# attend(): score tiles cut into six pieces, with new bank, wait and turn bookkeeping across the PE, ACT and SP queues

A Trainium2 kernel in raw Bass, reviewed for correctness before it was run.

## The reference

~~~python
import numpy as np
import jax
import jax.numpy as jnp
def _softmax(x, axis=-1):
    return jax.nn.softmax(x, axis=axis)
def _gelu(x):
    return jax.nn.gelu(x, approximate=True)
def _silu(x):
    return jax.nn.silu(x)
def _sigmoid(x):
    return jax.nn.sigmoid(x)
def _layernorm(x, axis=-1, eps=1e-05):
    m = jnp.mean(x, axis=axis, keepdims=True)
    v = jnp.var(x, axis=axis, keepdims=True)
    return (x - m) / jnp.sqrt(v + eps)
def _scatter_add(tgt, idx, src, axis=0):
    return tgt.at[idx].add(src)
def _segment_sum(src, seg, n):
    return jax.ops.segment_sum(src, seg, n)
kernel_name = 'mk_prb_d1_jaxref_r4_c99b77'
def setup_inputs(seed: int=0):
    np.random.seed(seed)
    _w = jnp.asarray
    def _L0_attn_setup():
        import jax, jax.numpy as jnp
        import numpy as np
        HIDDEN = 256
        HEADS = 16
        HEAD_DIM = HIDDEN // HEADS
        SCALE = HEAD_DIM ** (-0.5)
        key = jax.random.key(seed)
        ks = jax.random.split(key, 9)
        init = 1.0 / np.sqrt(HIDDEN)
        hidden_states = jax.random.normal(ks[0], (8, 256, HIDDEN), dtype=jnp.float32)
        def lin(k):
            kw, kb = jax.random.split(k)
            W = jax.random.uniform(kw, (HIDDEN, HIDDEN), jnp.float32, -init, init)
            b = jax.random.uniform(kb, (HIDDEN,), jnp.float32, -init, init)
            return (W, b)
        Wq, bq = lin(ks[1])
        Wk, bk = lin(ks[2])
        Wv, bv = lin(ks[3])
        Wo, bo = lin(ks[4])
        return {'hidden_states': hidden_states, 'Wq': Wq, 'bq': bq, 'Wk': Wk, 'bk': bk, 'Wv': Wv, 'bv': bv, 'Wo': Wo, 'bo': bo}
    _L0_attn_in = _L0_attn_setup()
    def _L0_ffn_setup():
        import jax, jax.numpy as jnp
        import numpy as np
        N_EXPERTS = 16
        TOPK = 2
        CAPACITY_FACTOR = 1.0
        EPS_GATE = 1e-06
        LN_EPS = 1e-05
        key = jax.random.key(seed)
        ks = jax.random.split(key, 8)
        B, S, D, F, E = (4, 512, 256, 1024, N_EXPERTS)
        Fp = F // E
        s = 0.02
        return {'x': jax.random.normal(ks[0], (B, S, D), dtype=jnp.float32), 'wg': s * jax.random.normal(ks[1], (D, E), dtype=jnp.float32), 'bg': jnp.zeros((E,), dtype=jnp.float32), 'w1': s * jax.random.normal(ks[2], (E, D, Fp), dtype=jnp.float32), 'b1': jnp.zeros((E, Fp), dtype=jnp.float32), 'w2': s * jax.random.normal(ks[3], (E, Fp, D), dtype=jnp.float32), 'b2': jnp.zeros((E, D), dtype=jnp.float32), 'gamma': jnp.ones((D,), dtype=jnp.float32), 'beta': jnp.zeros((D,), dtype=jnp.float32)}
    _L0_ffn_in = _L0_ffn_setup()
    _d = {'L0_attn_hidden_states': _L0_attn_in['hidden_states'], 'L0_attn_Wq': _L0_attn_in['Wq'], 'L0_attn_bq': _L0_attn_in['bq'], 'L0_attn_Wk': _L0_attn_in['Wk'], 'L0_attn_bk': _L0_attn_in['bk'], 'L0_attn_Wv': _L0_attn_in['Wv'], 'L0_attn_bv': _L0_attn_in['bv'], 'L0_attn_Wo': _L0_attn_in['Wo'], 'L0_attn_bo': _L0_attn_in['bo'], 'L0_ffn_wg': _L0_ffn_in['wg'], 'L0_ffn_bg': _L0_ffn_in['bg'], 'L0_ffn_w1': _L0_ffn_in['w1'], 'L0_ffn_b1': _L0_ffn_in['b1'], 'L0_ffn_w2': _L0_ffn_in['w2'], 'L0_ffn_b2': _L0_ffn_in['b2'], 'L0_ffn_gamma': _L0_ffn_in['gamma'], 'L0_ffn_beta': _L0_ffn_in['beta']}
    _x0 = _d['L0_attn_hidden_states']
    _d['L0_attn_hidden_states'] = jax.random.normal(jax.random.fold_in(jax.random.key(seed), 1), (4, 2048, 256), dtype=_x0.dtype)
    del _x0
    return _d
def reference(L0_attn_hidden_states, L0_attn_Wq, L0_attn_bq, L0_attn_Wk, L0_attn_bk, L0_attn_Wv, L0_attn_bv, L0_attn_Wo, L0_attn_bo, L0_ffn_wg, L0_ffn_bg, L0_ffn_w1, L0_ffn_b1, L0_ffn_w2, L0_ffn_b2, L0_ffn_gamma, L0_ffn_beta):
    def _L0_attn_ref(hidden_states, Wq, bq, Wk, bk, Wv, bv, Wo, bo):
        import jax, jax.numpy as jnp
        import numpy as np
        HIDDEN = 256
        HEADS = 16
        HEAD_DIM = HIDDEN // HEADS
        SCALE = HEAD_DIM ** (-0.5)
        b, s, d = hidden_states.shape
        q = (hidden_states @ Wq.T + bq).reshape(b, s, HEADS, HEAD_DIM)
        k = (hidden_states @ Wk.T + bk).reshape(b, s, HEADS, HEAD_DIM)
        v = (hidden_states @ Wv.T + bv).reshape(b, s, HEADS, HEAD_DIM)
        q = q * SCALE
        scores = jnp.einsum('bqhd,bkhd->bhqk', q, k)
        probs = jax.nn.softmax(scores.astype(jnp.float32), axis=-1).astype(scores.dtype)
        out = jnp.einsum('bhqk,bkhd->bqhd', probs, v).reshape(b, s, d)
        return out @ Wo.T + bo
    def _L0_ffn_ref(x, wg, bg, w1, b1, w2, b2, gamma, beta):
        import jax, jax.numpy as jnp
        import numpy as np
        N_EXPERTS = 16
        TOPK = 2
        CAPACITY_FACTOR = 1.0
        EPS_GATE = 1e-06
        LN_EPS = 1e-05
        B, S, D = x.shape
        E = wg.shape[1]
        capacity = int(CAPACITY_FACTOR * B)
        scores = jax.nn.softmax(x @ wg + bg, axis=-1)
        _, top_i = jax.lax.top_k(scores, TOPK)
        mask = jax.nn.one_hot(top_i, E, dtype=scores.dtype).sum(-2)
        masked = scores * mask
        denom = masked.sum(0, keepdims=True) + EPS_GATE
        route = masked / denom * capacity
        route_e = jnp.transpose(route, (2, 0, 1))
        max_len = S // 2
        _, seq_ids = jax.lax.top_k(route_e, max_len)
        seq_ids = jnp.sort(seq_ids, axis=-1)
        b_idx = jnp.arange(B)[None, :, None]
        xg = x[b_idx, seq_ids]
        h = jnp.einsum('ebld,edf->eblf', xg, w1) + b1[:, None, None, :]
        h = jax.nn.gelu(h, approximate=False)
        out = jnp.einsum('eblf,efd->ebld', h, w2) + b2[:, None, None, :]
        outs = jnp.zeros_like(x).at[b_idx, seq_ids].add(out)
        z = x + outs
        mu = z.mean(-1, keepdims=True)
        var = ((z - mu) ** 2).mean(-1, keepdims=True)
        return (z - mu) / jnp.sqrt(var + LN_EPS) * gamma + beta
    x = L0_attn_hidden_states
    xn = _layernorm(x, axis=-1)
    x = x + _L0_attn_ref(xn, L0_attn_Wq, L0_attn_bq, L0_attn_Wk, L0_attn_bk, L0_attn_Wv, L0_attn_bv, L0_attn_Wo, L0_attn_bo) + _L0_ffn_ref(xn, L0_ffn_wg, L0_ffn_bg, L0_ffn_w1, L0_ffn_b1, L0_ffn_w2, L0_ffn_b2, L0_ffn_gamma, L0_ffn_beta)
    return x
_drawn_inputs = setup_inputs
def setup_inputs(seed=0):
    import zlib
    import numpy as np
    out = dict(_drawn_inputs(seed))
    spreads = {'L0_ffn_bg': (0.0, 0.757),
     'L0_ffn_b1': (0.0, 2.0),
     'L0_ffn_b2': (0.0, 0.321),
     'L0_ffn_gamma': (1.0, 0.6),
     'L0_ffn_beta': (0.0, 0.8)}
    factors = {'L0_attn_Wq': 8.0,
     'L0_attn_bq': 8.0,
     'L0_attn_Wk': 8.0,
     'L0_attn_bk': 64.0,
     'L0_attn_Wv': 8.0,
     'L0_attn_bv': 5.15,
     'L0_attn_Wo': 4.423,
     'L0_attn_bo': 17.111,
     'L0_ffn_wg': 4.862,
     'L0_ffn_w1': 7.169,
     'L0_ffn_w2': 3.164}
    for name, (base, spread) in spreads.items():
        noise = np.random.default_rng([zlib.crc32(name.encode()), seed]).standard_normal(out[name].shape)
        drawn = base * np.exp(spread * noise) if base else spread * noise
        out[name] = jnp.asarray(drawn.astype(out[name].dtype))
    for name, factor in factors.items():
        out[name] = (out[name] * factor).astype(out[name].dtype)
    return out
~~~

## The kernel before

This version passed the check below.

Parts that the change does not touch are left out, as marked.

~~~python
from contextlib import ExitStack
import concourse.bass as bass
from concourse import mybir
from concourse.alu_op_type import AluOpType as ALU
F32 = mybir.dt.float32
BF16 = mybir.dt.bfloat16
I32 = mybir.dt.int32
F32R = mybir.dt.float32r
RING = 4
ACT = mybir.ActivationFunctionType
AX = mybir.AxisListType
ds = bass.ds
P = 128
B, S, D = 4, 2048, 256
H = 16
HD = D // H
E, F = 16, 64
TOPK_TOKENS = S // 2
TOKENS = B * S
TILES = TOKENS // P
BLK = 512
TPB = BLK // P
NBLK = TOKENS // BLK
BPS = S // BLK
ST = S // P
KC = D // P
EP = E // 2
HEADS = B * H
EPS_LN, EPS_GATE = 1e-5, 1e-6
SCALE = float(HD) ** -0.5
PARTS = 3
FEAT = 3 * HD
LOWER, UPPER = 0, 64
SHIFT = 2
VW = 32
# ... lines 36 to 45 left out
def build(nc, x, wqT, wkT, wvT, woT, bq, bk, bv, bo, wg, bg, w1, b1, w2, b2, gamma, beta, out):
    top = ExitStack()
    with top:
        def sb(name, shape, dt=F32, ctx=top):
            return ctx.enter_context(nc.sbuf_tensor(name, shape, dt))
        def ps(name, shape, ctx):
            return ctx.enter_context(nc.psum_tensor(name, shape, F32))
        def sem(name):
            return top.enter_context(nc.semaphore(name))
        q_parts = nc.dram_tensor("q_parts", [2, B * D, S], F32).ap()
        k_parts = nc.dram_tensor("k_parts", [2, B * D, S], F32).ap()
        att_dram = nc.dram_tensor("att_dram", [HEADS, P, BLK], F32).ap()
        mask_b = nc.dram_tensor("mask_b", [B * E, S], BF16).ap()
        inverse_dram = nc.dram_tensor("inverse_dram", [HEADS * BPS, PARTS, BLK], BF16).ap()
# ... lines 60 to 103 left out
def norm(nc, sem, sb, ps, t):
# ... lines 105 to 139 left out
    with nc.Block() as block:
# ... lines 141 to 152 left out
        def _(dve):
            dve.sem_inc(xn_done, 2)
            dve.sem_inc(taken, TPB)
            dve.sem_inc(logits_taken, 1)
            def statistics(blk, i, u):
                dve.wait_ge(x_loaded[u], i * 16 + 16)
# ... lines 159 to 191 left out
            with dve.Fori(0, (NBLK - 4) // 2) as i:
                for k in range(2):
                    turn = i * 2 + 1 + k
                    take(turn - 1)
                    scale(turn + 2, 1 - k)
                    statistics(turn + 3, i + 2, k)
            dve.wait_ge(later_in, 16 * len(later))
            dve.tensor_tensor(t["shift_bc"][:, :], t["shift_bc"][:, :], bo_bc[:, :], ALU.add)
            dve.tensor_scalar(t["bqs_col"][:, :], t["bq_col"][:, :], SCALE, None, ALU.mult)
            take(NBLK - 4)
            scale(NBLK - 1, 1)
# ... lines 203 to 205 left out
        def _(pool):
# ... lines 207 to 209 left out
            pool.affine_select(out=t["ident"][:, :], in_=t["ident"][:, :], compare_op=ALU.not_equal,
                               fill=1.0, base=0, pattern=[[-1, P]], channel_multiplier=1).then_inc(ident_made, 1)
            pool.sem_inc(rstd_done, 2)
            with pool.Fori(0, NBLK // 2) as i:
                for u in range(2):
                    blk = i * 2 + u
                    wait_apart(pool, mv_done, blk + 1, t["passed"][2])
                    pool.tensor_scalar(var[u][:, :], mv[u][:, :, 1], EPS_LN, None, ALU.add).then_inc(pool_chain, 1)
                    pool.tensor_copy(stats[:, ds(blk * TPB, TPB), 0], mv[u][:, :, 0])
                    pool.wait_ge(pool_chain, blk + 1)
# ... lines 220 to 229 left out
        def _(act):
# ... lines 231 to 234 left out
            act.activation(t["warm"][:, :], t["ident"][:, 0:1], ACT.Copy)
            act.sem_inc(ps_freed, 2)
            with act.Fori(0, NBLK // 2) as i:
                for u in range(2):
# ... lines 239 to 247 left out
        def _(pe):
            pe.sem_inc(transposed, 2)
            pe.sem_inc(projected, 2 * TPB)
            def transpose(blk, u):
                pe.wait_ge(xn_done, blk + 3)
# ... lines 253 to 277 left out
def project(nc, sem, sb, ps, t):
    M = 2 * KC
# ... lines 280 to 286 left out
    targets = [t["q_parts"], t["q_parts"], t["k_parts"], t["k_parts"]]
    scored = sem("p_scored")
    rounded = sem("p_rounded")
    split = sem("p_split")
    stored = [sem(f"p_stored{m}") for m in range(M)]
    shifted, exped = sem("p_shifted"), sem("p_exped")
    routed, route_t = sem("p_routed"), sem("p_route_t")
    masked, mask_stored = sem("p_masked"), sem("p_mask_stored")
# ... lines 295 to 301 left out
    order = sb("order", [P, E])
    denom = sb("denom", [P, ST, E])
    gt = sb("gt", [B * E, S])
    junk = gt[:, 0:S // 2].bitcast(BF16)
# ... lines 306 to 308 left out
    TOP = 30
# ... lines 310 to 317 left out
    with nc.Block() as block:
        @block.tensor
        def _(pe):
            def chunks(lo, hi):
                with pe.Fori(lo, hi) as blk:
                    for m in range(M):
                        pe.wait_ge(rounded, blk * M + m + 1)
                        for c in range(KC):
                            half = m % KC
                            ins = pe.matmul(qk_ps[m][:, :], weights[m][:, c, half * P:(half + 1) * P],
                                            t["tok_all"][:, ds(blk, 1), c * BLK:(c + 1) * BLK].rearrange("p n s -> p (n s)"),
                                            start=(c == 0), stop=(c == KC - 1))
                        ins.then_inc(scored, 1)
            chunks(0, NBLK // 4)
            pe.wait_ge(routed, 1)
            for s in range(ST):
                ins = pe.transpose(route_ps[:, s * P:(s + 1) * P], tmp[:, s * B:(s + 1) * B, :].rearrange("p b e -> p (b e)"),
                                   t["ident"][:, :])
# ... lines 336 to 338 left out
        def _(act):
            act.sem_inc(rounded, M)
            act.wait_ge(shifted, 1)
            act.activation(ex[:, :, :], lg[:, :, :], ACT.Exp).then_inc(exped, 1)
            with act.Fori(0, NBLK) as blk:
                for m in range(M):
                    act.wait_ge(scored, blk * M + m + 1)
                    act.wait_ge(split, blk * M + m + 1)
                    act.activation(f32s[m][:, :], qk_ps[m][:, :], ACT.Identity, bias=biases[m][:, m % KC:m % KC + 1], scale=scales[m])
# ... lines 348 to 354 left out
        def _(pool):
            pool.sem_inc(split, M)
            pool.iota(order_i[:, :], pattern=[[-1, E]], base=E, channel_multiplier=0)
            pool.iota(power_i[:, :], pattern=[[-1, TOP + 1]], base=127 + TOP, channel_multiplier=0).then_inc(ordered, 1)
# ... lines 359 to 363 left out
        def _(sp):
            for m in range(M):
                sp.sem_inc(stored[m], 16)
            def store(blk, m):
                row = (blk // BPS) * D + (m % KC) * P
# ... lines 369 to 377 left out
        def _(dve):
# ... lines 379 to 381 left out
            dve.tensor_tensor(lg[:, :, :], lg[:, :, :], wide(red), ALU.subtract).then_inc(shifted, 1)
            dve.wait_ge(exped, 1)
            do(dve.tensor_reduce(red[:, :], ex[:, :, :], AX.X, ALU.add))
            do(dve.reciprocal(red[:, :], red[:, :]))
            do(dve.tensor_tensor(ex[:, :, :], ex[:, :, :], wide(red), ALU.mult))
            dve.wait_ge(ordered, 1)
            do(dve.tensor_copy(order[:, :], order_i[:, :]))
            do(dve.tensor_scalar(power[:, :].bitcast(I32), power_i[:, :], 23, None, ALU.logical_shift_left))
            do(dve.tensor_copy(bits[:, :], power[:, :]))
            order_bc = order[:, :].unsqueeze(1).broadcast_to([P, TILES, E])
# ... lines 392 to 405 left out
            for b in range(2, B):
                do(dve.tensor_tensor(denom[:, :, :], denom[:, :, :], by_batch[:, b], ALU.add))
            do(dve.tensor_scalar(denom[:, :, :], denom[:, :, :], EPS_GATE, None, ALU.add))
            do(dve.reciprocal(denom[:, :, :], denom[:, :, :]))
            routes = tmp[:, :, :].rearrange("p (s b) e -> p b s e", b=B)
# ... lines 411 to 414 left out
            do(dve.tensor_copy(upper, route_ps[:, :].bitcast(BF16).rearrange("p (n two) -> p n two", two=2)[:, :, 1]))
            def try_bit(step, k, weights, last=False):
                step(dve.tensor_scalar(junk, weights, cand[:, :].bitcast(F32), None, ALU.is_ge, ALU.add,
                                       accum_out=count[:, :]))
                step(dve.tensor_scalar(drop[:, :], count[:, :], TOPK_TOKENS - 0.5, power[:, ds(k, 1)], ALU.is_lt, ALU.mult))
                if last:
                    step(dve.tensor_tensor(cand[:, :], cand[:, :], drop[:, :], ALU.bitwise_xor))
                else:
                    step(dve.scalar_tensor_tensor(cand[:, :], cand[:, :], drop[:, :], bits[:, ds(k + 1, 1)],
                                                  ALU.bitwise_xor, ALU.bitwise_or))
            STEP, UNROLL = 3, 3
            UPPER = TOP - 15
            for begin, weights in ((0, upper), (UPPER, route_ps[:, :])):
                with dve.Fori(begin // UNROLL, (begin + UPPER) // UNROLL) as i:
                    step = Chain(dve, loop_chain, i * (STEP * UNROLL))
                    for j in range(UNROLL):
                        try_bit(step, i * UNROLL + j, weights)
            try_bit(do, TOP, route_ps[:, :], last=True)
            bound = cand[:, :].bitcast(F32)
            do(dve.tensor_scalar(gt[:, :], route_ps[:, :], bound, None, ALU.is_gt, ALU.add, accum_out=count[:, :]))
            do(dve.tensor_scalar(need[:, :], count[:, :], -1.0, float(TOPK_TOKENS), ALU.mult, ALU.add))
            do(dve.tensor_scalar(eq[:, :], route_ps[:, :], bound, None, ALU.is_equal))
            do(dve.tensor_tensor_scan(cum[:, :], eq[:, :], eq[:, :], 0.0, ALU.add, ALU.max))
            do(dve.scalar_tensor_tensor(eq[:, :], cum[:, :], need[:, :], eq[:, :], ALU.is_le, ALU.mult))
            do(dve.tensor_tensor(gt[:, :], gt[:, :], eq[:, :], ALU.add))
            dve.tensor_copy(mask16, gt[:, :]).then_inc(masked, 1)
def experts(nc, sem, sb, ps, t):
    QTR = EP // 4
# ... lines 443 to 462 left out
    AHEAD = 2
    def xn(blk):
        return tok_all[:, ds(blk, 1), :].rearrange("p n s -> p (n s)")
    flat = lambda a: a[:, :, :].rearrange("p k d -> p (k d)")
    w1_cols = [slice(q * 2 * P, (q + 1) * 2 * P) for q in range(4)]
# ... lines 468 to 490 left out
    with nc.Block() as block:
        @block.sync
        def _(sp):
# ... lines 494 to 514 left out
            tokens(0)
            def step(blk, following=True):
                for q in range(4):
                    if q < 2 or following:
                        sp.wait_ge(gated, blk * EP + (q + 1) * QTR)
                        masks(blk + q // 2, (q + 2) % 4)
                    if q == 1 and not (isinstance(blk, int) and blk == 0):
                        sp.wait_ge(based, blk + 2)
                        tokens(blk)
# ... lines 524 to 528 left out
        def _(pe):
            pe.sem_inc(used, 2)
            def hide(blk, u, e):
                n = blk * EP + e
# ... lines 533 to 537 left out
                for c in range(KC):
                    col = slice(c * BLK, (c + 1) * BLK)
                    hi, lo = xn_hi[u][:, col], xn_lo[u][:, col]
                    for k, (w, v) in enumerate(((w1_hi[:, c, pair], hi), (w1_hi[:, c, pair], lo), (w1_lo[:, c, pair], hi))):
                        ins = pe.matmul(h_ps[e % 2][:, :], w, v, start=(c == 0 and k == 0), stop=(c == KC - 1 and k == 2))
                ins.then_inc(hidden, 1)
            def unhide(blk, u, e):
                pe.wait_ge(piece_split, 5 + e // 4)
                pe.wait_ge(split, blk * EP + e + 3)
                for k in range(TPB):
# ... lines 548 to 550 left out
                    for m, (v, w) in enumerate(((hi, w2_hi), (hi, w2_lo), (lo, w2_hi))):
                        ins = pe.matmul(o_ps[k], v, w[:, e, :], start=(e == 0 and m == 0), stop=False)
                ins.then_inc(used, 1)
            def block_step(blk, u, following=True):
                for e in range(EP):
                    if e + AHEAD < EP:
# ... lines 557 to 561 left out
                for k in range(TPB):
                    pe.matmul(o_ps[k], mask_rows[:, k * P:(k + 1) * P], t["b2_rows"][:, :],
                              start=False, stop=True).then_inc(summed, 1)
            for e in range(AHEAD):
                hide(0, 0, e)
# ... lines 567 to 572 left out
        def _(act):
            act.activation(t["warm"][:, :], t["ident"][:, 0:1], ACT.Gelu)
            act.sem_inc(gelu, 2)
            act.sem_inc(split, 2)
            def round_xn(blk, u):
                act.activation(xn_hi[u][:, :], xn(blk), ACT.Copy).then_inc(xn_rounded, 1)
            def hidden_units(blk, e):
# ... lines 580 to 585 left out
                act.activation(g_hi[e % 2][:, :], g[e % 2][:, :], ACT.Copy).then_inc(rounded, 1)
            def block_step(blk, u, following=True):
                for e in range(EP):
                    hidden_units(blk, e)
                    if following and e == 1:
                        act.wait_ge(hidden, blk * EP)
                        round_xn(blk + 1, 1 - u)
# ... lines 593 to 605 left out
        def _(dve):
            dve.sem_inc(z_done, TPB)
            def gate(blk, e):
                q = e // QTR
# ... lines 610 to 644 left out
            def split_xn(blk, u):
                dve.wait_ge(xn_rounded, blk + 1)
                dve.tensor_tensor(xn_lo[u][:, :], xn(blk), xn_hi[u][:, :].bitcast(F32), ALU.subtract).then_inc(xn_split, 1)
            def gates(blk, u, last=True, following=True):
                for e in range(EP):
                    gate(blk, e)
                    if last and e == AHEAD - 1:
                        add_sum(blk - 1)
                        statistics(blk - 1)
                    if last and e == AHEAD:
                        scale(blk - 1)
                    if last and e == AHEAD + 1:
                        times_gamma(blk - 1)
                    if following and e == AHEAD + 2:
                        split_xn(blk + 1, 1 - u)
                    if e == EP - 1:
# ... lines 661 to 667 left out
            dve.wait_ge(piece_split, 6)
            gates(0, 0, last=False)
            with dve.Fori(0, NBLK // 2 - 1) as i:
                for u in range(2):
# ... lines 672 to 678 left out
        def _(pool):
            pool.sem_inc(based, 2)
            def split_units(blk, e):
                n = blk * EP + e
                pool.wait_ge(rounded, n + 1)
                pool.tensor_tensor(g_lo[e % 2][:, :], g[e % 2][:, :], g_hi[e % 2][:, :].bitcast(F32), ALU.subtract).then_inc(split, 1)
            def invert(blk):
                chain = Chain(pool, pool_chain, blk)
                wait_apart(pool, mv_done, blk + 1, t["passed"][2])
                chain(pool.tensor_scalar(var[:, :], mv[:, :, 1], EPS_LN, None, ALU.add))
                pool.tensor_tensor(rstd[:, :], var[:, :], t["minus_half"][:, :], ALU.pow).then_inc(rstd_done, 1)
            def finish(blk):
                pool.wait_ge(shifted, blk + 1)
                pool.wait_ge(scaled, blk + 1)
                pool.tensor_tensor(tok_all[:, ds(blk, 1), :].rearrange("p n (k d) -> p (n k) d", k=TPB),
                                   z[:, :, :], x_in[:, :, :], ALU.add).then_inc(based, 1)
            def block_step(blk, last=True):
                for e in range(EP):
                    split_units(blk, e)
                    if last and e == AHEAD - 1:
                        invert(blk - 1)
                    if last and e == AHEAD + 1:
                        finish(blk - 1)
            block_step(0, last=False)
            with pool.Fori(1, NBLK) as blk:
                block_step(blk)
            invert(NBLK - 1)
            finish(NBLK - 1)
def attend(nc, sem, sb, ps, t):
    R = 3
    U = 6
    QB = S // BLK
    PAIRS = ST * 2
    EARLY = 10
    TURN_AT, TURN_AFTER = 13, 1
    LAG = 2
    SLOTS = ST * QB + 1
    LOADS = 4
    ROUNDS = (HEADS - 4) // U
    q_feat = [sb(f"q_feat{r}", [P, S], F32R) for r in range(2)]
    k_feat = [sb(f"k_feat{r}", [P, S], F32R) for r in range(2)]
    prob = [sb(f"prob{r}", [P, S]) for r in range(R)]
    v_head = [sb(f"v_head{r}", [P, ST, VW]) for r in range(R)]
    att = [sb(f"att{r}", [P, BLK]) for r in range(2)]
    half_max = [sb(f"half_max{r}", [P, ST, 2]) for r in range(R)]
    row_max = [sb(f"row_max{r}", [P, ST]) for r in range(R)]
    shift = sb("shift", [P, SHIFT, ST], F32R)
    shift_t = sb("shift_t", [SHIFT * ST, P], F32R)
    s_ps = [ps(f"s_ps{r}", [P, BLK]) for r in range(R)]
    m_ps = [ps(f"m_ps{r}", [P, 2 * BLK]) for r in range(2)]
    a_ps = ps("a_ps", [P, BLK])
    LOW, UP = slice(LOWER, LOWER + FEAT), slice(UPPER, UPPER + FEAT + SHIFT)
    SHIFT_ROWS = slice(UPPER + FEAT, UPPER + FEAT + SHIFT)
    fed_low = [sem(f"a_fed_low{r}") for r in range(2)]
    fed_up = [sem(f"a_fed_up{r}") for r in range(2)]
    piece = sem("a_piece")
    maxed = sem("a_maxed")
    row_maxed = sem("a_row_maxed")
    shift_rounded = sem("a_shift_rounded")
    shift_done = sem("a_shift")
    shift_in = sem("a_shift_in")
    scored = sem("a_scored")
    exped = sem("a_exped")
    weighed = sem("a_weighed")
    v_ready = sem("a_v_ready")
    att_read = sem("a_att_read")
    att_out = [sem(f"a_att_out{r}") for r in range(2)]
    sums_in, sums_inverted, sem_inv_chain = sem("a_sums_in"), sem("a_sums_inverted"), sem("a_inv_chain")
    sums = t["num_ring"][0][:, 0, :]
    spread_f, spread_chain = prob[2][0:H * PARTS, 0:D], sem("a_spread")
    ones_set, ones_made = sem("a_ones_set"), sem("a_ones_made")
    def slot(g, kt, qb, turn=True):
        return 1 + g * SLOTS + kt * QB + qb + (turn and (kt, qb) > (TURN_AT, TURN_AFTER))
    def turn_slot(g):
        return 1 + g * SLOTS + TURN_AT * QB + TURN_AFTER + 1
    def tile(g, kt):
        return g * ST + kt
    with nc.Block() as block:
        @block.gpsimd
        def _(pool):
            pool.memset(prob[0][96:P, :], 1.0).then_inc(ones_set, 1)
            pool.wait_ge(ones_set, 1)
            for r in range(R):
                pool.memset(v_head[r][:, :, :], 1.0).then_inc(ones_set, 1)
            pool.wait_ge(ones_set, 1 + R)
            pool.memset(spread_f, 1.0).then_inc(spread_chain, 1)
            pool.wait_ge(spread_chain, 1)
            pool.affine_select(out=spread_f, in_=spread_f, compare_op=ALU.is_ge, fill=0.0, base=0,
                               pattern=[[-PARTS, H], [0, HD]], channel_multiplier=1).then_inc(spread_chain, 1)
            pool.wait_ge(spread_chain, 2)
            pool.affine_select(out=spread_f, in_=spread_f, compare_op=ALU.is_ge, fill=0.0, base=PARTS - 1,
                               pattern=[[PARTS, H], [0, HD]], channel_multiplier=-1).then_inc(spread_chain, 1)
            pool.wait_ge(spread_chain, 3)
            pool.tensor_copy(t["spread"][:, :], spread_f).then_inc(spread_chain, 1)
            pool.wait_ge(spread_chain, 4)
            def copy_v(n, r):
# ... lines 775 to 782 left out
            split_shift(0, 0)
            def step(g, r, following=True, more=True):
                if more:
                    pool.wait_ge(weighed, tile(g, 0) + R)
                    copy_v(g + 2, (r + 2) % R)
                if following:
                    split_shift(g + 1, (r + 1) % R)
            step(0, 0, more=False)
            with pool.Fori(0, ROUNDS) as i:
                for r in range(1, U + 1):
                    step(i * U + r, r)
            for g in range(1 + ROUNDS * U, HEADS):
                step(g, g, following=g + 1 < HEADS, more=g + 2 < HEADS)
        @block.sync
        def _(sp):
            def feed(n, u, where, done):
                q, k = (t[w][:, ds(n * HD, HD), :] for w in ("q_parts", "k_parts"))
                pair, single = slice(where, where + 2 * HD), slice(where + 2 * HD, where + FEAT)
                sp.dma_start(q_feat[u][pair, :].bitcast(F32), q).then_inc(done[u], 16)
                sp.dma_start(k_feat[u][pair, :].bitcast(F32), k[0:1].broadcast_to([2, HD, S])).then_inc(done[u], 16)
                sp.dma_start(q_feat[u][single, :].bitcast(F32), q[0:1].rearrange("k d s -> (k d) s")).then_inc(done[u], 16)
                sp.dma_start(k_feat[u][single, :].bitcast(F32), k[1:2].rearrange("k d s -> (k d) s")).then_inc(done[u], 16)
            def put_shift(c, u):
                sp.wait_ge(exped, c + 1 + R)
                sp.dma_start(q_feat[u][SHIFT_ROWS, :].bitcast(F32).rearrange("k (q p) -> k q p", p=P),
                             shift_t[:, :].bitcast(F32)).then_inc(shift_in, 16)
            def put_att(g, r):
                sp.wait_ge(att_read, g + 2)
                sp.dma_start(t["att_dram"][ds(g, 1)].rearrange("n p s -> (n p) s"), att[r][:, :]).then_inc(att_out[r], 16)
            for r in range(2):
                sp.sem_inc(att_out[r], 16)
            for n in range(2):
                feed(n, n, LOWER, fed_low)
            sp.wait_ge(ones_made, 2)
            feed(0, 0, UPPER, fed_up)
            sp.wait_ge(piece, PAIRS)
            feed(2, 0, LOWER, fed_low)
            put_shift(0, 0)
            def step(g, r, first=False, following=True, third=True):
                if following:
                    if not first:
                        sp.wait_ge(scored, slot(g, 0, 0))
                    feed(g + 1, (r + 1) % 2, UPPER, fed_up)
                if not first:
                    put_att(g - 1, (r - 1) % 2)
                if following:
                    put_shift(turn_slot(g), (r + 1) % 2)
                if third:
                    sp.wait_ge(piece, (g + 2) * PAIRS)
                    feed(g + 3, (r + 3) % 2, LOWER, fed_low)
            step(0, 0, first=True)
            with sp.Fori(0, ROUNDS) as i:
                for r in range(1, U + 1):
                    step(i * U + r, r)
            for g in range(1 + ROUNDS * U, HEADS):
                step(g, g, following=g + 1 < HEADS, third=False)
                if g == HEADS - 3:
                    for u in range(2):
                        sp.wait_ge(att_out[u], 16 * (HEADS // 4 + 1))
                    sp.dma_start(sums, sum_rows(t, 0)).then_inc(sums_in, 16)
            sp.dma_start(t["woT_sb"][:, :, :], t["woT"].rearrange("(c p) n -> p c n", p=P)).then_inc(t["out_loaded"][0], 16)
            sp.wait_ge(sums_inverted, 1)
            sp.dma_start(t["inverse_dram"][0:P], t["inv_parts"][:, :, :]).then_inc(sums_in, 16)
            sp.wait_ge(sums_in, 32)
            load_block(sp, t, 0, 0)
            put_att(HEADS - 1, (HEADS - 1) % 2)
            for u in range(2):
                sp.wait_ge(att_out[u], 16 * (HEADS // 2 + 1))
        @block.scalar
        def _(act):
            act.sem_inc(exped, R)
            act.sem_inc(att_read, 1)
            act.wait_ge(ones_set, 1)
            act.wait_ge(spread_chain, 4)
            for u in range(2):
                act.activation(k_feat[u][96:P, :], prob[0][96:P, :], ACT.Copy).then_inc(ones_made, 1)
            def exp(g, r, kt, qb, turn):
                if qb == 0:
                    act.wait_ge(weighed, tile(g, kt) + 1)
                act.wait_ge(scored, slot(g, kt, qb, turn) + 1)
                act.activation(prob[tile(r, kt) % R][:, qb * BLK:(qb + 1) * BLK], s_ps[slot(r, kt, qb, turn) % R][:, :],
                               ACT.Exp).then_inc(exped, 1)
            def round_shift(n, r):
                act.wait_ge(row_maxed, n + 1)
                act.activation(shift[:, 0, :], row_max[r % R][:, :], ACT.Copy).then_inc(shift_rounded, 1)
            def read_shift(n, c, u, first=False):
                act.wait_ge(scored, c + 1)
                if not first:
                    act.wait_ge(shift_in, n * 16)
                act.activation(shift_t[:, :], s_ps[u][0:SHIFT * ST, 0:P], ACT.Copy).then_inc(exped, 1)
            def collect(g, it, r):
                act.wait_ge(weighed, tile(g + 1, 0) + R)
                act.wait_ge(att_out[r % 2], (it * (U // 2) + r // 2) * 16 + 16)
                act.activation(att[r % 2][:, :], a_ps[:, :], ACT.Copy).then_inc(att_read, 1)
            def step(g, it, r, first=False, following=True):
                for kt in range(ST):
                    for qb in range(QB):
                        exp(g, r, kt, qb, following)
                        if following and (kt, qb) == (TURN_AT - 1, QB - 2):
                            round_shift(g + 1, r + 1)
                        if following and (kt, qb) == (TURN_AT, TURN_AFTER):
                            read_shift(g + 1, turn_slot(g), turn_slot(r) % R)
                    if kt == LAG - 1 and not first:
                        collect(g - 1, it, r - 1)
            round_shift(0, 0)
            read_shift(0, 0, 0, first=True)
            step(0, 0, 0, first=True)
            with act.Fori(0, ROUNDS) as i:
                for r in range(1, U + 1):
                    step(i * U + r, i, r)
            for g in range(1 + ROUNDS * U, HEADS):
                step(g, 0, g, following=g + 1 < HEADS)
            collect(HEADS - 1, 0, HEADS - 1)
        @block.tensor
        def _(pe):
            pe.sem_inc(weighed, R)
            def wait_fed(n_r, it, done):
                pe.wait_ge(done[n_r % 2], (it * (U // 2) + n_r // 2 + 1) * 16 * LOADS)
            def pass1(n, it, r, p, k):
                if k == 0:
                    if p == 0:
                        wait_fed(r, it, fed_low)
                    pe.wait_ge(maxed, n * PAIRS + p + 1)
                qt, half = divmod(p, 2)
                key = half * 2 * BLK + k * BLK
                ins = pe.matmul(m_ps[p % 2][:, k * BLK:(k + 1) * BLK], q_feat[r % 2][LOW, qt * P:(qt + 1) * P],
                                k_feat[r % 2][LOW, key:key + BLK], start=True, stop=True)
                if k == 1:
                    ins.then_inc(piece, 1)
            def turn(n, c, u):
                pe.wait_ge(exped, c + 1)
                wait_apart(pe, shift_done, n + 1, t["passed"][1])
                pe.transpose(s_ps[u][0:SHIFT * ST, 0:P], shift[:, :, :].rearrange("p k q -> p (k q)").bitcast(F32),
                             t["ident"][:, :]).then_inc(scored, 1)
            def score(g, it, r, kt, qb, turn):
                if (kt, qb) == (0, 0):
                    wait_fed(r, it, fed_up)
                    pe.wait_ge(shift_in, (g + 1) * 16)
                pe.wait_ge(exped, slot(g, kt, qb, turn) + 1)
                pe.matmul(s_ps[slot(r, kt, qb, turn) % R][:, :], k_feat[r % 2][UP, kt * P:(kt + 1) * P],
                          q_feat[r % 2][UP, qb * BLK:(qb + 1) * BLK], start=True, stop=True).then_inc(scored, 1)
            def weigh(g, r, kt, turn):
                if kt == 0:
                    pe.wait_ge(v_ready, g + 1)
                    pe.wait_ge(att_read, g + 1)
                pe.wait_ge(exped, slot(g, kt, QB - 1, turn) + 1 + R)
                for qb in range(QB):
                    ins = pe.matmul(a_ps[qb * VW:(qb + 1) * VW, :], v_head[r % R][:, kt, :],
                                    prob[tile(r, kt) % R][:, qb * BLK:(qb + 1) * BLK],
                                    start=(kt == 0), stop=(kt == ST - 1))
                ins.then_inc(weighed, 1)
            def step(g, it, r, first=False, following=True, after=True):
                def half(kt, k):
                    p = 2 * kt + EARLY + k
                    if p < PAIRS and following:
                        return lambda j: pass1(g + 1, it, r + 1, p, j)
                    if p >= PAIRS and after:
                        return lambda j: pass1(g + 2, it, r + 2, p - PAIRS, j)
                    return lambda j: None
                for kt in range(ST):
                    a, b = half(kt, 0), half(kt, 1)
                    score(g, it, r, kt, 0, following)
                    a(0)
                    a(1)
                    score(g, it, r, kt, 1, following)
                    if following and kt == TURN_AT:
                        turn(g + 1, turn_slot(g), turn_slot(r) % R)
                    if kt >= LAG:
                        weigh(g, r, kt - LAG, following)
                    elif not first:
                        weigh(g - 1, r - 1, ST + kt - LAG, True)
                    score(g, it, r, kt, 2, following)
                    b(0)
                    b(1)
                    score(g, it, r, kt, 3, following)
            for p in range(PAIRS):
                for k in range(2):
                    pass1(0, 0, 0, p, k)
            for p in range(EARLY):
                if p == EARLY // 2:
                    turn(0, 0, 0)
                for k in range(2):
                    pass1(1, 0, 1, p, k)
            step(0, 0, 0, first=True)
            with pe.Fori(0, ROUNDS) as i:
                for r in range(1, U + 1):
                    step(i * U + r, i, r)
            for g in range(1 + ROUNDS * U, HEADS):
                step(g, 0, g, following=g + 1 < HEADS, after=g + 2 < HEADS)
            for kt in range(ST - LAG, ST):
                weigh(HEADS - 1, HEADS - 1, kt, False)
        @block.vector
        def _(dve):
            dve.sem_inc(maxed, 2)
            def maxima(n, r):
                for p in range(PAIRS):
                    dve.wait_ge(piece, n * PAIRS + p + 1)
                    if p == 0 and not (isinstance(n, int) and n < R):
                        dve.wait_ge(shift_done, n - R + 1)
                    dve.tensor_reduce(half_max[r][:, p // 2, p % 2:p % 2 + 1], m_ps[p % 2][:, :], AX.X, ALU.max).then_inc(maxed, 1)
                dve.wait_ge(maxed, n * PAIRS + PAIRS + 2)
                dve.tensor_reduce(row_max[r][:, :], half_max[r][:, :, :], AX.X, ALU.max, negate=True).then_inc(row_maxed, 1)
            for n in range(R):
                maxima(n, n)
# ... lines 987 to 991 left out
            invert_sums(dve, t, sums, sem_inv_chain, sums_inverted)
def sum_rows(t, half):
    return t["att_dram"].rearrange("n (j r) s -> (n j) r s", r=VW)[half * P:(half + 1) * P, HD, :]
def invert_sums(dve, t, sums, chain_sem, done):
    chain, parts = Chain(dve, chain_sem), t["inv_parts"]
# ... lines 997 to 1009 left out
def output(nc, sem, sb, ps, t):
    AHEAD = 2
# ... lines 1012 to 1017 left out
    LOADS = KC + 1
    first = lambda u: 16 if u == 0 else 0
    sums = sb("sums2", [P, BLK])
    sums_in, sums_inverted, inv_chain = sem("o_sums_in"), sem("o_sums_inverted"), sem("o_inv_chain")
# ... lines 1022 to 1029 left out
    with nc.Block() as block:
# ... lines 1031 to 1048 left out
        def _(dve):
            dve.sem_inc(added, 4)
            dve.sem_inc(divided, 2)
            def divide(i, u):
                dve.wait_ge(spread_out, i * RING + u + 1)
# ... lines 1054 to 1076 left out
        def _(pe):
            def hand_out(i, u):
                pe.wait_ge(loaded[u], (i + 1) * 16 * LOADS + first(u))
                pe.wait_ge(divided, i * RING + u + 1)
                for c in range(KC):
                    ins = pe.matmul(inv_ps[u % 2][:, c, :], t["spread"][:, c * P:(c + 1) * P], inv[u][:, :], start=True, stop=True)
                ins.then_inc(spread_out, 1)
            def project(i, u):
                blk = i * RING + u
                pe.wait_ge(split, blk + 1)
                for j in range(2):
                    pe.wait_ge(added, blk * 2 + j + 1)
                    for k in range(2):
                        tok = (2 * j + k) * P
                        for c in range(KC):
                            hi, lo = (part[u][:, c, tok:tok + P] for part in (num_hi, num_lo))
                            for m, (v, w) in enumerate(((hi, wo_hi), (hi, wo_lo), (lo, wo_hi))):
                                ins = pe.matmul(y_ps[2 * (u % 2) + j][:, k, :], v, w[:, c, :],
                                                start=(c == 0 and m == 0), stop=(c == KC - 1 and m == 2))
                    ins.then_inc(projected, 1)
            pe.sem_inc(projected, 2 * RING)
            for u in range(AHEAD):
                hand_out(0, u)
# ... lines 1100 to 1118 left out
        def _(act):
            for u in range(2):
                act.sem_inc(stored[u], 16)
            act.wait_ge(loaded[0], 16 * (LOADS + 1))
            act.activation(wo_hi[:, :, :], t["woT_sb"][:, :, :], ACT.Copy).then_inc(wo_rounded, 1)
# ... lines 1124 to 1144 left out
def kernel(**inputs):
# ... lines 1146 to 1163 left out
    args = {k: nc.dram_tensor(f"in_{k}", v.shape, F32, kind="ExternalInput").ap() for k, v in a.items()}
    args["out"] = nc.dram_tensor("out", (TOKENS, D), F32, kind="ExternalOutput").ap()
    build(nc, **args)
    r = run_bass_kernel_spmd(nc, [{f"in_{k}": v for k, v in a.items()}], core_ids=[0])
    return r.results[0]["out"].reshape(B, S, D)
~~~

## The change

The change lets the exponentials start sooner and lets PSUM be refilled sooner. The first and last query blocks of each key tile are scored and exponentiated in halves of 256 columns, while the middle two stay whole. `piece_of` numbers the pieces for `scored` and `exped`, `bank` keeps the rotation over three PSUM banks, and `freed_by` names the exact piece whose read releases the columns about to be written. The shift transpose moves to the end of key tile 12, and `weigh` moves to the head of each tile's turn.

~~~diff
--- before.py
+++ after.py
@@ -709,9 +709,12 @@
     U = 6
     QB = S // BLK
     PAIRS = ST * 2
     EARLY = 10
-    TURN_AT, TURN_AFTER = 13, 1
+    TURN_AT = 12
+    PER_TILE = QB + 2
+    PIECES = ST * PER_TILE + 1
+    HALVES = {0: (0, 0), 1: (0, 1), PER_TILE - 2: (QB - 1, 0), PER_TILE - 1: (QB - 1, 1)}
     LAG = 2
     SLOTS = ST * QB + 1
     LOADS = 4
     ROUNDS = (HEADS - 4) // U
@@ -746,12 +749,37 @@
     sums_in, sums_inverted, sem_inv_chain = sem("a_sums_in"), sem("a_sums_inverted"), sem("a_inv_chain")
     sums = t["num_ring"][0][:, 0, :]
     spread_f, spread_chain = prob[2][0:H * PARTS, 0:D], sem("a_spread")
     ones_set, ones_made = sem("a_ones_set"), sem("a_ones_made")
-    def slot(g, kt, qb, turn=True):
-        return 1 + g * SLOTS + kt * QB + qb + (turn and (kt, qb) > (TURN_AT, TURN_AFTER))
-    def turn_slot(g):
-        return 1 + g * SLOTS + TURN_AT * QB + TURN_AFTER + 1
+    def bank(g, kt, qb, turn=True):
+        return (1 + g * SLOTS + kt * QB + qb + (turn and kt > TURN_AT)) % R
+    def piece_of(g, kt, k, turn=True):
+        return 1 + g * PIECES + kt * PER_TILE + k + (turn and kt > TURN_AT)
+    def turn_piece(g):
+        return 1 + g * PIECES + (TURN_AT + 1) * PER_TILE
+    def turn_bank(g):
+        return (1 + g * SLOTS + (TURN_AT + 1) * QB) % R
+    def freed_by_turn(g):
+        return piece_of(g, TURN_AT, 2)
+    def columns(k):
+        if k in HALVES:
+            qb, half = HALVES[k]
+            return qb, half * BLK // 2, BLK // 2
+        return k - 1, 0, BLK
+    def freed_by(g, kt, k, turn=True):
+        if k >= PER_TILE - 2:
+            return piece_of(g, kt, k - PER_TILE + 2, turn)
+        after_turn = kt == TURN_AT + 1 and turn
+        if kt == 0:
+            before, last = g - 1, ST - 1
+        else:
+            before, last = g, kt - 1
+        whole = turn or kt == 0
+        if k == 2:
+            return piece_of(before, last, 3 if not after_turn else PER_TILE - 1, whole)
+        if k == 3:
+            return turn_piece(g) if after_turn else piece_of(before, last, PER_TILE - 1, whole)
+        return piece_of(before, last, 2 if not after_turn else 3, whole)
     def tile(g, kt):
         return g * ST + kt
     with nc.Block() as block:
         @block.gpsimd
@@ -802,9 +830,9 @@
                 sp.dma_start(k_feat[u][pair, :].bitcast(F32), k[0:1].broadcast_to([2, HD, S])).then_inc(done[u], 16)
                 sp.dma_start(q_feat[u][single, :].bitcast(F32), q[0:1].rearrange("k d s -> (k d) s")).then_inc(done[u], 16)
                 sp.dma_start(k_feat[u][single, :].bitcast(F32), k[1:2].rearrange("k d s -> (k d) s")).then_inc(done[u], 16)
             def put_shift(c, u):
-                sp.wait_ge(exped, c + 1 + R)
+                sp.wait_ge(exped, c + 1)
                 sp.dma_start(q_feat[u][SHIFT_ROWS, :].bitcast(F32).rearrange("k (q p) -> k q p", p=P),
                              shift_t[:, :].bitcast(F32)).then_inc(shift_in, 16)
             def put_att(g, r):
                 sp.wait_ge(att_read, g + 2)
@@ -820,14 +848,14 @@
             put_shift(0, 0)
             def step(g, r, first=False, following=True, third=True):
                 if following:
                     if not first:
-                        sp.wait_ge(scored, slot(g, 0, 0))
+                        sp.wait_ge(scored, piece_of(g, 0, 0))
                     feed(g + 1, (r + 1) % 2, UPPER, fed_up)
                 if not first:
                     put_att(g - 1, (r - 1) % 2)
                 if following:
-                    put_shift(turn_slot(g), (r + 1) % 2)
+                    put_shift(turn_piece(g), (r + 1) % 2)
                 if third:
                     sp.wait_ge(piece, (g + 2) * PAIRS)
                     feed(g + 3, (r + 3) % 2, LOWER, fed_low)
             step(0, 0, first=True)
@@ -849,20 +877,20 @@
             for u in range(2):
                 sp.wait_ge(att_out[u], 16 * (HEADS // 2 + 1))
         @block.scalar
         def _(act):
-            act.sem_inc(exped, R)
             act.sem_inc(att_read, 1)
             act.wait_ge(ones_set, 1)
             act.wait_ge(spread_chain, 4)
             for u in range(2):
                 act.activation(k_feat[u][96:P, :], prob[0][96:P, :], ACT.Copy).then_inc(ones_made, 1)
-            def exp(g, r, kt, qb, turn):
-                if qb == 0:
+            def exp(g, r, kt, k, turn):
+                if k == 0:
                     act.wait_ge(weighed, tile(g, kt) + 1)
-                act.wait_ge(scored, slot(g, kt, qb, turn) + 1)
-                act.activation(prob[tile(r, kt) % R][:, qb * BLK:(qb + 1) * BLK], s_ps[slot(r, kt, qb, turn) % R][:, :],
-                               ACT.Exp).then_inc(exped, 1)
+                qb, at, n = columns(k)
+                act.wait_ge(scored, piece_of(g, kt, k, turn) + 1)
+                act.activation(prob[tile(r, kt) % R][:, qb * BLK + at:qb * BLK + at + n],
+                               s_ps[bank(r, kt, qb, turn)][:, at:at + n], ACT.Exp).then_inc(exped, 1)
             def round_shift(n, r):
                 act.wait_ge(row_maxed, n + 1)
                 act.activation(shift[:, 0, :], row_max[r % R][:, :], ACT.Copy).then_inc(shift_rounded, 1)
             def read_shift(n, c, u, first=False):
@@ -875,14 +903,14 @@
                 act.wait_ge(att_out[r % 2], (it * (U // 2) + r // 2) * 16 + 16)
                 act.activation(att[r % 2][:, :], a_ps[:, :], ACT.Copy).then_inc(att_read, 1)
             def step(g, it, r, first=False, following=True):
                 for kt in range(ST):
-                    for qb in range(QB):
-                        exp(g, r, kt, qb, following)
-                        if following and (kt, qb) == (TURN_AT - 1, QB - 2):
+                    for k in range(PER_TILE):
+                        exp(g, r, kt, k, following)
+                        if following and (kt, k) == (TURN_AT - 1, PER_TILE - 2):
                             round_shift(g + 1, r + 1)
-                        if following and (kt, qb) == (TURN_AT, TURN_AFTER):
-                            read_shift(g + 1, turn_slot(g), turn_slot(r) % R)
+                    if following and kt == TURN_AT:
+                        read_shift(g + 1, turn_piece(g), turn_bank(r))
                     if kt == LAG - 1 and not first:
                         collect(g - 1, it, r - 1)
             round_shift(0, 0)
             read_shift(0, 0, 0, first=True)
@@ -908,25 +936,28 @@
                 ins = pe.matmul(m_ps[p % 2][:, k * BLK:(k + 1) * BLK], q_feat[r % 2][LOW, qt * P:(qt + 1) * P],
                                 k_feat[r % 2][LOW, key:key + BLK], start=True, stop=True)
                 if k == 1:
                     ins.then_inc(piece, 1)
-            def turn(n, c, u):
-                pe.wait_ge(exped, c + 1)
+            def turn(n, u, freed=None):
+                if freed is not None:
+                    pe.wait_ge(exped, freed + 1)
                 wait_apart(pe, shift_done, n + 1, t["passed"][1])
                 pe.transpose(s_ps[u][0:SHIFT * ST, 0:P], shift[:, :, :].rearrange("p k q -> p (k q)").bitcast(F32),
                              t["ident"][:, :]).then_inc(scored, 1)
-            def score(g, it, r, kt, qb, turn):
-                if (kt, qb) == (0, 0):
+            def score(g, it, r, kt, k, turn):
+                if (kt, k) == (0, 0):
                     wait_fed(r, it, fed_up)
                     pe.wait_ge(shift_in, (g + 1) * 16)
-                pe.wait_ge(exped, slot(g, kt, qb, turn) + 1)
-                pe.matmul(s_ps[slot(r, kt, qb, turn) % R][:, :], k_feat[r % 2][UP, kt * P:(kt + 1) * P],
-                          q_feat[r % 2][UP, qb * BLK:(qb + 1) * BLK], start=True, stop=True).then_inc(scored, 1)
+                qb, at, n = columns(k)
+                if not (isinstance(g, int) and g == 0 and kt == 0 and k < 3):
+                    pe.wait_ge(exped, freed_by(g, kt, k, turn) + 1)
+                pe.matmul(s_ps[bank(r, kt, qb, turn)][:, at:at + n], k_feat[r % 2][UP, kt * P:(kt + 1) * P],
+                          q_feat[r % 2][UP, qb * BLK + at:qb * BLK + at + n], start=True, stop=True).then_inc(scored, 1)
             def weigh(g, r, kt, turn):
                 if kt == 0:
                     pe.wait_ge(v_ready, g + 1)
                     pe.wait_ge(att_read, g + 1)
-                pe.wait_ge(exped, slot(g, kt, QB - 1, turn) + 1 + R)
+                pe.wait_ge(exped, piece_of(g, kt, PER_TILE - 1, turn) + 1)
                 for qb in range(QB):
                     ins = pe.matmul(a_ps[qb * VW:(qb + 1) * VW, :], v_head[r % R][:, kt, :],
                                     prob[tile(r, kt) % R][:, qb * BLK:(qb + 1) * BLK],
                                     start=(kt == 0), stop=(kt == ST - 1))
@@ -940,28 +971,30 @@
                         return lambda j: pass1(g + 2, it, r + 2, p - PAIRS, j)
                     return lambda j: None
                 for kt in range(ST):
                     a, b = half(kt, 0), half(kt, 1)
-                    score(g, it, r, kt, 0, following)
-                    a(0)
-                    a(1)
-                    score(g, it, r, kt, 1, following)
-                    if following and kt == TURN_AT:
-                        turn(g + 1, turn_slot(g), turn_slot(r) % R)
                     if kt >= LAG:
                         weigh(g, r, kt - LAG, following)
                     elif not first:
                         weigh(g - 1, r - 1, ST + kt - LAG, True)
+                    score(g, it, r, kt, 0, following)
+                    a(0)
+                    score(g, it, r, kt, 1, following)
+                    a(1)
                     score(g, it, r, kt, 2, following)
+                    score(g, it, r, kt, 3, following)
                     b(0)
+                    score(g, it, r, kt, 4, following)
                     b(1)
-                    score(g, it, r, kt, 3, following)
+                    score(g, it, r, kt, 5, following)
+                    if following and kt == TURN_AT:
+                        turn(g + 1, turn_bank(r), freed_by_turn(g))
             for p in range(PAIRS):
                 for k in range(2):
                     pass1(0, 0, 0, p, k)
             for p in range(EARLY):
                 if p == EARLY // 2:
-                    turn(0, 0, 0)
+                    turn(0, 0)
                 for k in range(2):
                     pass1(1, 0, 1, p, k)
             step(0, 0, 0, first=True)
             with pe.Fori(0, ROUNDS) as i:
~~~

## The check

The check is the build for the chip, then a run in the instruction-level simulator with its race detector on. The run must end, and the outputs must be finite and agree with the reference within bounds. The ways it can end:

A. it passes
B. a data race: two accesses to the same memory (SBUF, PSUM or DRAM) that nothing orders, a PSUM bank conflict among them
C. a semaphore race: a wait that different increments can meet, or an increment or clear that is not ordered with a wait and can change what the wait sees
D. deadlock or hang: instructions wait on each other for ever, whether the build finds the cycle, the simulator stops, or the run times out
E. NaN or inf turns up in an output or on the way
F. wrong values: finite, but they differ from the reference by more than the check allows
G. a read of memory that was never written or still holds another tile's data, or an access out of bounds
H. the build refuses the kernel: no space, an operand or instruction that the hardware rules do not allow, or a check of the builder such as low-precision accumulation
I. the chip stops the program with an error

## The review, before the run

**Numbering.** `PER_TILE` is 6 and `PIECES` is 97.
- Piece 0 is the opening turn. Head g starts at 1 + 97g, its turn is at +78, and key tile 13 starts at +79.
- PE issues scores 0 to 5 and then the turn. ACT issues six `exp` calls and then `read_shift`. Both follow this order.
- The last piece of head g-1 is 97g, so SP's `wait_ge(scored, piece_of(g, 0, 0))` still covers every score of the buffer that `feed` overwrites.
- With the initial `sem_inc(exped, R)` gone, reading piece n leaves `exped` at n+1. `put_shift` and `weigh` both dropped the `R` offset to match.

**Bank rotation.** `SLOTS` is 65 and 6·65 = 390 divides by 3, so using `r` in place of `g` inside the `Fori` is sound. The previous user of each bank is the slot three earlier.
- Block 0 follows the previous tile's block 1 (piece 2).
- Block 1 follows block 2 (piece 3).
- Block 2 follows block 3 (piece 5).
- Block 3 follows block 0 of its own tile (pieces 0 and 1).
- After the turn these become piece 3, piece 5 and the turn, as `after_turn` says.
- For g=0, kt=0, k=3, `piece_of(-1, 15, 5)` is 1-97+90+5+1 = 0, the opening turn, which is right. The k<3 exemption covers banks 1 and 2, which are still unused.
- Head 63 has `turn=False`, and `whole` handles its first tile.

By bytes, no piece is overwritten before it is read.

**Ordering inside one bank.** This place deserves the least trust. Pieces 0 and 1 are `[:, 0:256]` and `[:, 256:512]` of one `s_ps` tensor, which is one 2 KiB bank. Both wait on the same old piece through `freed_by`.
- Once piece 0 increments `scored`, ACT may read `s_ps[bank][:, 0:256]`. PE meanwhile runs `a(0)` and writes columns 256:512 of that bank. No wait in `score` for k=1 refers to ACT's read of piece 0.
- Pieces 4 and 5 have the same problem.
- The sharpest case is k=4. It waits for `piece_of(g, kt, 0) + 1`, so it is released when ACT finishes piece 0. ACT's next instruction reads piece 1, in the other half of the bank that PE is now writing.

For g=0, kt=0 with real numbers: block 0 is slot 1 and block 3 is slot 4, both bank 1. PE's piece 4 needs `exped >= 2`, while ACT's read of piece 1 is what raises `exped` to 3. The two accesses are unordered, on all 128 partitions.

The Trainium skill's PSUM page says that a TensorE write and a ScalarE read on one bank and quadrant collide even at disjoint columns, and that nothing arbitrates. The old code always handed over whole banks: `s_ps` in full, and `m_ps` as two banks. Separating the halves by columns does not close this.

**Deadlock.**
- `weigh(g, 0)` at the head of kt=2 needs `collect(g-1)`. That needs kt=1's pieces, the last two weighs of g-1 and, through `att_out`, SP's store of the earlier head that used the same `att` buffer, all issued earlier.
- The last first-pass piece of head g+1 is at kt=10, before `round_shift` at (11, 4).
- The turn after kt=12 needs the Pool's split, which that `round_shift` feeds. No cycle found.

**Buffers.**
- `prob` is guarded by `weighed` at k==0, and `weigh` waits for piece 5.
- `shift_t` is guarded by `shift_in`.
- `q_feat` and `k_feat` upper rows are guarded by `scored`.
- `a_ps` is guarded by `att_read`.

**Numerics, build and written bits.** The 256-column matmuls are legal and each is its own start/stop group. A second `start=True` clears bits in the bank but not data. The column slices rejoin into exactly 2048 columns.

Chances: A 0.14, B 0.78, C 0.02, D 0.02, E 0.01, F 0.01, G 0.01, H 0.01, I 0.00.

Forecast: B

## The result

The version failed with a data race.

~~~text
PsumBankConflict: PSUM bank conflict (core 0): Activation READ(s_ps1) and the earlier PE WRITE(s_ps1) both use PSUM bank 1, partitions 0-31, and nothing orders them: the earlier instruction is PE instruction #2856 and engine Activation is only synchronized with PE instructions through #2854. Two engines may not access one 2048-byte PSUM bank within the same 32-partition quadrant at the same time, reads included and whether or not their bytes overlap (here partitions 0-127 on PE and 0-127 on Activation): the bank is one single-ported RAM per partition and the hardware does not arbitrate. On trn2 the NEFF runs to completion and NRT reports TRAINIUM_NC_ERROR_TYPE_PSUM_COLLISION (NRT_EXEC_COMPLETED_WITH_ERR, code 1004), a colliding read can return corrupted data and a colliding Activation or DVE write is mostly dropped; measured for every pairing of a PE write, an Activation read or write and a DVE read or write in one block, clean across quadrants and across banks. Order the two with a semaphore wait, or put them on different banks. (neuron-cc's scheduler fences such pairs, in a pass concourse does not run; Tile serializes the accesses to each PSUM bank.)
Prior Instruction I-7243 :  PE Matmult out=[dt.float32@s_ps1_set+256:[[512, 128], [1, 256]]] in=[dt.float32r@q_feat0_set+131328:[[2048, 50], [1, 256]], dt.float32r@k_feat0_set+131072:[[2048, 50], [1, 128]]] start_tensor_calc=True stop_tensor_calc=True tile_size=(64, 128) tile_position=(64, 0)  update:S[a_scored]++1
Current Instruction I-3526 : ACT Activation wait:S[a_scored]>=2 out=[dt.float32@prob0_set:[[2048, 128], [1, 256]]] in=[dt.float32@s_ps1_set:[[512, 128], [1, 256]], 0, 1, 0] func=ActivationFunctionType.Exp  update:S[a_exped]++1
~~~

## Why

The fault is that ownership of `s_ps` is now passed by half bank, while the machine needs it passed by whole bank. `HALVES` and `columns(k)` cut blocks 0 and 3 into columns 0:256 and 256:512. Both halves stay in the tensor picked by `bank(r, kt, qb, turn)`, and a [128, 512] fp32 tensor fills one 2048-byte bank.

The message concerns the first two scores of the first head, counted out:

- `bank(0, 0, 0)` is 1 % 3 = 1, so block 0 lives in `s_ps1`.
- The opening transpose raises `scored` to 1, and piece 0 raises it to 2. `piece_of(0, 0, 0)` is 1, so ACT's first `exp` waits for `scored` >= 2, which is the wait in the message.
- PE's order is `score(..., 0, ...)`, `a(0)`, `score(..., 1, ...)`. No `weigh` comes first, because `first` is true.
- Piece 1 writes `s_ps1_set+256` from `q_feat0_set+131328`. That offset is 64·2048 + 256, so it is columns 256:512 of block 0. For g=0, kt=0, k<3 it has no wait on `exped` at all.

ACT is therefore released by piece 0, while PE goes on through `a(0)` to piece 1. PE #2854, #2855 and #2856 fit piece 0, the one first-pass matmul and piece 1. ACT reads columns 0:256 of bank 1, PE writes columns 256:512 of it, and no wait orders the two.

The g=0 exemption is not the root. Elsewhere `freed_by` gives k=1 the same old piece as k=0, so piece 1 never waits for the read of piece 0.

By reading, two more pairs in the same bank are unordered. The tool stopped at the first and does not show them:

- PE's piece 4 waits only for the read of piece 0 (`piece_of(g, kt, k - PER_TILE + 2, turn)`), so it can meet ACT's read of piece 1.
- ACT's read of piece 4 waits only for piece 4, so it can meet PE's write of piece 5.

No repair is shown. The smallest one that the evidence supports, not run, has two parts:

- In `exp`, for k = 0 and k = `PER_TILE - 2`, wait for `piece_of(g, kt, k + 1, turn) + 1`. ACT then starts on a bank only after both halves are written.
- In `freed_by`, for k >= `PER_TILE - 2`, return `piece_of(g, kt, 1, turn)`. Block 3 then starts only after block 0 is wholly read.

This orders all three pairs with real semaphores, so it would cure them rather than quiet the check. By reading it adds no cycle: piece 1 waits for nothing newer than piece 0 does, and the waits in `a(0)`, on maxima and at key tile 11 also on a feed, do not need the pending `exp`. The cost is most of what the halves were for, since PE and ACT no longer share a bank in time.

Putting the halves in banks of their own is not a small edit. Three `s_ps` banks, two `m_ps` tensors of two banks each and `a_ps` already make eight.

The turn's new place, the earlier `weigh`, and the dropped `sem_inc(exped, R)` with its matching offsets have no part in this conflict. The run does not settle whether anything else would fail after a repair, or whether the repaired version would still gain time.

## On a chip

It can do harm on a chip. The Trainium skill's PSUM page reports that a TensorE write overlapping a ScalarE read in one bank and quadrant raises the collision error even at disjoint columns: the run ends with status 1004, and the read can return wrong data. How often the two would overlap in this kernel is not shown.

## The review in hindsight

The review was right, and the deciding step was to stop counting bytes and ask about the bank: "No wait in `score` for k=1 refers to ACT's read of piece 0." It had first shown that no piece is overwritten before it is read, and did not let that close the matter.

The tool's pair is exactly the first one the review listed, piece 1 written during the read of piece 0. The review called piece 4 against piece 1 "the sharpest case" and worked its numbers there (`exped >= 2` against 3). That pair is also unordered by reading, but the first conflict needed no later piece: it is already there at the head's first two scores, where the k<3 exemption leaves piece 1 with no wait on `exped` at all. The review took that exemption as a matter of unused banks, which is right: the wait it drops would not have ordered this pair either. Working numbers for k=0 and k=1 would have given the reported wait, `scored` >= 2.

## What to carry to other kernels

When a change cuts a PSUM tile into pieces so that one engine fills part while another reads part, check the handover by bank and 32-partition quadrant, not by columns alone. For each pair of pieces in one bank, look for a wait that orders the write of one with the read of the other, in both directions and also for the next user of the bank. A byte-exact reuse proof is not enough. Count the banks too: if all eight are taken, finer pieces cannot be moved to banks of their own unless another tensor gives some up.
